# A change to a kernel

A Trainium2 kernel in raw Bass. Each change is traced through the code before it is run; then its result is given, and at the end why.

## The inputs

The reference program's inputs, by name, type and shape:

~~~text
x: float32 [2, 256, 128]
ctx_1024: float32 [2, 512, 128]
L0_xattn_Wq: float32 [128, 128]
L0_xattn_bq: float32 [128]
L0_xattn_Wk: float32 [128, 128]
L0_xattn_bk: float32 [128]
L0_xattn_Wv: float32 [128, 128]
L0_xattn_bv: float32 [128]
L0_xattn_Wo: float32 [128, 128]
L0_xattn_bo: float32 [128]
L0_ffn_w_red: float32 [128, 16]
L0_ffn_wg: float32 [8, 16]
L0_ffn_w1: float32 [8, 128, 512]
L0_ffn_b1: float32 [8, 512]
L0_ffn_w2: float32 [8, 512, 128]
L0_ffn_b2: float32 [8, 128]
L1_xattn_wq: float32 [128, 128]
L1_xattn_wk: float32 [64, 128]
L1_xattn_wv: float32 [64, 128]
L1_xattn_wo: float32 [128, 128]
L1_xattn_ln_gamma: float32 [128]
L1_xattn_ln_beta: float32 [128]
L1_ffn_router_W: float32 [128, 15]
L1_ffn_router_b: float32 [15]
L1_ffn_sW1: float32 [128, 128]
L1_ffn_sb1: float32 [128]
L1_ffn_sW2: float32 [128, 128]
L1_ffn_sb2: float32 [128]
L1_ffn_eW1: float32 [15, 128, 128]
L1_ffn_eb1: float32 [15, 128]
L1_ffn_eW2: float32 [15, 128, 128]
L1_ffn_eb2: float32 [15, 128]
~~~

## The kernel

This version passes the check below. Parts that the changes do not touch are left out, as marked.

~~~python
from contextlib import ExitStack
import numpy as np
import concourse.bass as bass
from concourse import mybir
F32 = mybir.dt.float32
BF16 = mybir.dt.bfloat16
U32 = mybir.dt.uint32
ALU = mybir.AluOpType
ACT = mybir.ActivationFunctionType
AX = mybir.AxisListType.X
P = 128
D = 128
B = 2
R = 2
NQ = R * P
NK = 512
KT = NK // P
H = 16
DH = D // H
NG = H // 4
E0, F0, GD = 8, 512, 16
FC = F0 // P
E1 = 15
TOP = 3
QSCALE = float(1.0 / np.sqrt(DH))
LN_EPS = 1e-5
MAGIC = 1.5 * 2.0 ** 23
TWO_ONES = float(np.array([0x3F803F80], np.uint32).view(np.float32)[0])
LOWEST = -3.0e38
MARK = 3.0e38
K_PART = (0, 1, 2, 0, 1, 0)
Q_PART = (0, 0, 0, 1, 1, 2)
K_RUNS = ((0, 3, 0, True), (3, 2, 0, True), (5, 1, 0, True))
Q_RUNS = ((0, 3, 0, False), (3, 2, 1, False), (5, 1, 2, False))
SHIFT_ROW = 8 * len(K_PART)
def value_head(layer, s):
    a, p = divmod(s, 8)
    return 2 * p + a if layer == 0 else 2 * (p // 2) + a
def key_group(layer, s):
    return s % 8 if layer == 0 else (s % 8) // 2
def build_schedule():
    steps = []
    def attention(layer, first, last, extra):
        g0, g1 = 8 * layer, 8 * layer + 8
        for g in range(first, last):
            for i in range(4):
                if i == 1 and g0 <= g + 1 < g1:
                    steps.append(("max_rows", g + 1))
                if g0 <= g + 2 < g1:
                    steps.append(("scores", g + 2, i))
                if g0 <= g < g1:
                    steps.append(("exp", g, i))
                if g0 <= g - 1 < g1:
                    steps.append(("values", g - 1, i))
                steps.extend(extra.get((g, i), []))
    steps += [("stats", "q0", 0), ("norm", "q0", 0), ("ctx_turn", 0), ("w0_turn",), ("turn", "q0", 0), ("kproj", 0, 0),
              ("qproj", 0, 0), ("kstack", 0, 0), ("qstack", 0, 0), ("load_w1",), ("load_small",), ("ctx_turn", 1), ("stats", "q0", 1),
              ("norm", "q0", 1), ("bulk",), ("turn", "q0", 1), ("vproj", 0, 0), ("kproj", 0, 1), ("qproj", 0, 1),
              ("kstack", 0, 1), ("qstack", 0, 1)]
    attention(0, -2, 9, {
        (-2, 0): [("vproj", 0, 1)],
        (0, 1): [("ctx_measure",)],
        (0, 2): [("load_expert", 0)],
        (0, 3): [("ctx_quant",)],
        (1, 1): [("w1_measure",)],
        (1, 2): [("load_expert", 1)],
        (1, 3): [("w1_quant",), ("bias_turn",)],
        (2, 1): [("wg_norm",), ("w1_turn",)],
        (2, 2): [("ctxq_turn", 0), ("load_expert", 2)],
        (2, 3): [("ctxq_turn", 1)],
        (3, 0): [("kproj", 1, 0)],
        (3, 1): [("vproj", 1, 0)],
        (3, 2): [("kproj", 1, 1), ("kstack", 1, 0), ("load_expert", 3)],
        (3, 3): [("vproj", 1, 1)],
        (4, 1): [("kstack", 1, 1)],
        (4, 2): [("load_expert", 4)],
        (4, 3): [("load_expert", 5)],
        (5, 0): [("out_turn", 0, 0)],
        (5, 1): [("att_turn", 0, 0)],
        (5, 2): [("out_proj", 0, 0), ("stats", "f0", 0)],
        (5, 3): [("norm", "f0", 0), ("load_expert", 6)],
        (6, 0): [("turn", "f0", 0), ("load_expert", 7)],
        (6, 1): [("red0", 0)],
        (6, 2): [("logits0", 0)],
        (6, 3): [("gate_exp0", 0)],
        (7, 0): [("pick0", 0)],
    })
    def experts0(b, extra):
        for e in range(-1, E0):
            for q in range(2):
                if e + 1 < E0:
                    steps.append(("hidden0", b, e + 1, q))
                if e >= 0:
                    steps.append(("output0", b, e, q))
                steps.extend(extra.get((e, q), []))
    experts0(0, {
        (-1, 1): [("out_turn", 0, 1)],
        (0, 0): [("att_turn", 0, 1)],
        (0, 1): [("out_proj", 0, 1), ("stats", "f0", 1)],
        (1, 0): [("norm", "f0", 1)],
        (1, 1): [("turn", "f0", 1)],
        (2, 0): [("red0", 1)],
        (2, 1): [("logits0", 1)],
        (3, 0): [("pick0", 1)],
    })
    early = {
        (0, 0): [("end0", 0), ("stats", "q1", 0)],
        (0, 1): [("norm", "q1", 0)],
        (1, 0): [("quant", "q1", 0)],
        (1, 1): [("turn", "q1", 0)],
        (2, 0): [("qproj", 1, 0), ("qstack", 1, 0)],
    }
    for n in range(6):
        early.setdefault((4 + (n + 1) // 2, (n + 1) % 2), []).append(("scores", 8 + n // 4, n % 4))
    early[6, 1].append(("gate_exp0", 1))
    experts0(1, early)
    steps += [("end0", 1), ("stats", "q1", 1), ("max_rows", 8), ("scores", 9, 2), ("norm", "q1", 1), ("scores", 9, 3),
              ("quant", "q1", 1)]
    attention(1, 8, 17, {
        (8, 0): [("turn", "q1", 1)],
        (8, 1): [("qproj", 1, 1)],
        (8, 3): [("qstack", 1, 1)],
        (13, 0): [("out_turn", 1, 0), ("stats", "o1", 0)],
        (13, 1): [("norm", "o1", 0)],
        (13, 2): [("quant", "o1", 0)],
        (13, 3): [("att_turn", 1, 0)],
        (14, 0): [("out_proj", 1, 0), ("stats", "f1", 0)],
        (14, 1): [("norm", "f1", 0)],
        (14, 2): [("turn", "f1", 0)],
        (14, 3): [("logits1", 0)],
        (15, 1): [("pick1", 0)],
    })
    def experts1(b, extra):
        for e in range(-2, E1 + 1):
            if e + 2 <= E1:
                steps.append(("hidden1", b, e + 2))
            if e >= 0:
                steps.append(("output1", b, e, 0))
                steps.append(("output1", b, e, 1))
            steps.extend(extra.get(e, []))
        steps.append(("store", b))
# ... lines 142 to 154 left out
SCHEDULE = build_schedule()
X_FILLS = {
# ... lines 157 to 163 left out
X_COUNT = {}
# ... lines 165 to 169 left out
ORDER = {}
for _s in SCHEDULE:
    ORDER.setdefault(_s[0], []).append(_s)
def nth(*step):
    return ORDER[step[0]].index(step) + 1
def transformer(nc, x, ctx, Wq, bq, Wk, bk, Wv, bv, Wo, bo, w_red, wg, w1, b1, w2, b2, wq1, wk1, wv1, wo1,
                gamma, beta, rW, rb, sW1, sb1, sW2, sb2, eW1, eb1, eW2, eb2, out):
    with ExitStack() as stack:
        def sb(name, shape, dt=F32):
            return stack.enter_context(nc.sbuf_tensor(name, shape, dt))
        def sem(name):
            return stack.enter_context(nc.semaphore(name))
# ... lines 182 to 191 left out
        gamma_b = sb("gamma_b", [P, D])
        beta_b = sb("beta_b", [P, D])
# ... lines 194 to 197 left out
        hn = sb("hn", [P, B, R, D])
# ... lines 199 to 203 left out
        mv = sb("mv", [P, R, 2])
        vareps = sb("vareps", [P, R])
        rstd = sb("rstd", [P, R])
        sumsq = sb("sumsq", [P, R])
# ... lines 208 to 214 left out
        junk = sb("junk", [P, R, D])
# ... lines 216 to 234 left out
        K = [sb("K0", [P, B, 8, NK], BF16), sb("K1", [P, B, 4, NK], BF16)]
        Q = [sb(f"Q{n}", [P, B, H, NQ], BF16) for n in range(2)]
        V = [sb("V0", [P, B, KT, H, 32]), sb("V1", [P, B, KT, 8, 32])]
# ... lines 238 to 283 left out
        k_dram = [[nc.dram_tensor(f"k_dram{n}{b}", [6, 2, 64 // (n + 1), NK], BF16, kind="Internal").ap() for b in range(B)]
                  for n in range(2)]
        q_dram = [[nc.dram_tensor(f"q_dram{n}{b}", [6, 2, 64, NQ], BF16, kind="Internal").ap() for b in range(B)]
                  for n in range(2)]
        SA = [stack.enter_context(nc.psum_tensor(f"SA{n}", [P, 512], F32)) for n in range(2)]
        SB = [stack.enter_context(nc.psum_tensor(f"SB{n}", [P, 512], F32)) for n in range(2)]
        OB = stack.enter_context(nc.psum_tensor("OB", [P, 512], F32))
        MB = stack.enter_context(nc.psum_tensor("MB", [P, 512], F32))
        X = [stack.enter_context(nc.psum_tensor(f"X{n}", [P, 512], F32)) for n in range(2)]
        YB = [OB, MB]
        Y1 = [OB, MB, SA[0], SA[1]]
        in_x, in_ctx, in_w0, in_bias0 = [sem("in_x0"), sem("in_x1")], [sem("in_ctx0"), sem("in_ctx1")], sem("in_w0"), sem("in_bias0")
        in_bo, in_gb, in_w1n = sem("in_bo"), sem("in_gb"), sem("in_w1n")
# ... lines 297 to 304 left out
        s_kp, s_qp = sem("s_kp"), sem("s_qp")
# ... lines 306 to 308 left out
        s_qst = [[sem(f"s_qst{n}{b}") for b in range(B)] for n in range(2)]
        s_stats, s_rstd, s_norm, s_sq, s_rms, s_quant = (sem("s_stats"), sem("s_rstd"), sem("s_norm"), sem("s_sq"),
                                                         sem("s_rms"), sem("s_quant"))
        s_xres, s_bqs = sem("s_xres"), sem("s_bqs")
# ... lines 313 to 320 left out
        s_v, s_p = sem("s_v"), sem("s_p")
        GQ = 8 * 2
        stage_in = {"q0": xin, "f0": x1, "q1": x2, "o1": att, "f1": x3}
        def fill_view(t):
            return t.rearrange("p g k -> p (g k)").bitcast(F32)
        def xread(bank, *step):
            return x_read[bank], X_COUNT[bank, step]
        def split_group(g):
            return g // 8, g % 8 // NG, g % NG
        def split(engine, then, full, rest, parts, done):
            then(engine.tensor_copy(parts[:, 0, :], full))
            then(engine.tensor_tensor(rest, full, parts[:, 0, :], ALU.subtract))
            then(engine.tensor_copy(parts[:, 1, :], rest))
            engine.tensor_tensor(parts[:, 2, :], rest, parts[:, 1, :], ALU.subtract).then_inc(done, 1)
        block = stack.enter_context(nc.Block())
        @block.sync
        def _(sp):
            sp.dma_start(xin[:, 0, :, :], x[0].rearrange("(r p) d -> p r d", p=P)).then_inc(in_x[0], 16)
            for b in range(B):
                sp.dma_start(cx[:, b * KT:(b + 1) * KT, :], ctx[b].rearrange("(k p) d -> p k d", p=P)).then_inc(in_ctx[b], 16)
                if b == 0:
                    sp.dma_start(xin[:, 1, :, :], x[1].rearrange("(r p) d -> p r d", p=P)).then_inc(in_x[1], 16)
            def write_blocks(parts, runs, dram, written):
                rows, _, cols = parts.shape
                for j, m, part, rising in runs:
                    src = parts[:, part:part + m, :] if rising else parts[:, part:part + 1, :].broadcast_to([rows, m, cols])
                    sp.dma_start(dram[j:j + m].rearrange("m a r c -> (a r) m c"), src).then_inc(written, 16)
            def read_stack(dst, dram, done):
                for a in range(2):
                    sp.dma_start(dst(a)[64 * a:64 * a + SHIFT_ROW].rearrange("r s c -> r (s c)"),
                                 dram[:, a].rearrange("j (d s) c -> j d (s c)", d=DH)).then_inc(done, 16)
            for step in SCHEDULE:
                kind = step[0]
                if kind == "kproj":
                    _, n, b = step
                    sp.wait_ge(s_kp, nth(*step))
                    write_blocks(kp[0:P // (n + 1), :, :], K_RUNS, k_dram[n][b], s_kwr[n][b])
                elif kind == "qproj":
                    _, n, b = step
                    sp.wait_ge(s_qp, nth(*step))
                    write_blocks(qp[:, :, :], Q_RUNS, q_dram[n][b], s_qwr[n][b])
                elif kind == "kstack":
                    _, n, b = step
                    sp.wait_ge(s_kwr[n][b], 16 * len(K_RUNS))
                    if (n, b) == (0, 0):
                        sp.wait_ge(s_const, 1)
                    else:
                        sp.wait_ge(s_pfill, 2 if n == 0 else 5)
                    read_stack(lambda a: K[n][:, b, :, :], k_dram[n][b], s_kst[n][b])
                elif kind == "qstack":
                    _, n, b = step
                    sp.wait_ge(s_qwr[n][b], 16 * len(Q_RUNS))
                    if (n, b) == (0, 0):
                        sp.wait_ge(s_const, 4)
                    else:
                        sp.wait_ge(s_pfill, 3 if n == 0 else 6)
                    read_stack(lambda a: Q[n][:, b, 8 * a:8 * a + 8, :], q_dram[n][b], s_qst[n][b])
                elif kind == "load_w1":
                    sp.dma_start(w1n[:, 0, :], wq1).then_inc(in_w1n, 16)
                    sp.dma_start(w1n[0:64, 1, :], wk1).then_inc(in_w1n, 16)
                    sp.dma_start(w1n[64:128, 1, :], wv1).then_inc(in_w1n, 16)
                    sp.dma_start(w1n[:, 2, :], wo1).then_inc(in_w1n, 16)
                elif kind == "load_small":
                    sp.dma_start(b1r[:, :], b1.rearrange("e (c f) -> (e c) f", c=FC)).then_inc(in_route, 16)
                    sp.dma_start(b2r[:, :], b2).then_inc(in_route, 16)
# ... lines 386 to 391 left out
                    sp.dma_start(rWs[:, :], rW).then_inc(in_route, 16)
                    sp.dma_start(gamma_b[:, :], gamma.rearrange("(o d) -> o d", o=1).broadcast_to([P, D])).then_inc(in_gb, 16)
                    sp.dma_start(beta_b[:, :], beta.rearrange("(o d) -> o d", o=1).broadcast_to([P, D])).then_inc(in_gb, 16)
                    sp.dma_start(rb_b[:, :], rb.rearrange("(o d) -> o d", o=1).broadcast_to([P, E1])).then_inc(in_gb, 16)
                elif kind == "load_expert":
                    e = step[1]
                    sp.dma_start(w1s[:, e, :], w1[e]).then_inc(in_f0, 16)
# ... lines 399 to 417 left out
        def _(pool):
            count = [0]
            def then(ins):
                count[0] += 1
                ins.then_inc(s_p, 1)
                pool.wait_ge(s_p, count[0])
# ... lines 424 to 433 left out
            for step in SCHEDULE:
                kind = step[0]
                if kind == "stats":
                    _, stage, b = step
                    pool.wait_ge(s_stats, nth(*step))
                    then(pool.tensor_scalar(vareps[:, :], mv[:, :, 1], 1.0, LN_EPS, ALU.mult, ALU.add))
                    pool.tensor_tensor(rstd[:, :], vareps[:, :], expo[:, 0:R], ALU.pow).then_inc(s_rstd, 1)
                elif kind == "norm" and step[1] in ("q1", "o1"):
                    pool.wait_ge(s_sq, NORMQ.index(step) + 1)
                    then(pool.tensor_scalar(ms[:, :], sumsq[:, :], 1.0 / D, 1e-6, ALU.mult, ALU.add))
                    pool.tensor_tensor(rms[:, :], ms[:, :], expo[:, 0:R], ALU.pow).then_inc(s_rms, 1)
# ... lines 445 to 497 left out
        def _(act):
            for n, w in enumerate((Wk, Wq, Wv, Wo)):
                act.dma_start(w0n[:, n, :], w).then_inc(in_w0, 16)
            for step in SCHEDULE:
# ... lines 502 to 506 left out
                elif kind == "ctxq_turn":
                    c = step[1]
                    act.wait_ge(x_full[c], X_COUNT[c, step])
                    act.wait_ge(*xread(1, "vproj", 0, 1))
                    act.wait_ge(*xread(0, "kproj", 0, 1))
                    act.activation(ctxT[:, c * NK:(c + 1) * NK], X[c][:, :], ACT.Copy).then_inc(x_read[c], 1)
                elif kind == "kproj":
# ... lines 514 to 517 left out
                    if nth(*step) > 1:
                        act.wait_ge(s_kp, nth(*step) - 1)
                    rows = P // (n + 1)
                    if n == 0:
                        act.activation(kf[:, :], X[0][:, :], ACT.Identity, bias=bias3[:, 1:2]).then_inc(x_read[0], 1)
                    else:
                        act.activation(kf[0:rows, :], X[0][0:rows, :], ACT.Copy).then_inc(x_read[0], 1)
                elif kind == "qproj":
                    _, n, b = step
                    act.wait_ge(x_full[1], X_COUNT[1, step])
                    if nth(*step) > 1:
                        act.wait_ge(s_qp, nth(*step) - 1)
                    if n == 0:
                        act.wait_ge(s_bqs, 1)
                        act.activation(qf[:, :], X[1][:, 0:NQ], ACT.Identity, bias=bqs[:, :], scale=QSCALE).then_inc(x_read[1], 1)
                    else:
                        act.activation(qf[:, :], X[1][:, 0:NQ], ACT.Copy, scale=QSCALE).then_inc(x_read[1], 1)
                elif kind == "vproj":
                    _, n, b = step
                    heads = H // (n + 1)
                    act.wait_ge(x_full[1], X_COUNT[1, step])
                    act.wait_ge(s_pfill, (1, 4)[b] if n == 0 else 7)
                    act.activation(V[n][:, b].rearrange("p k h c -> p (k h) c")[:, :, 0:DH],
                                   X[1][:, 0:KT * heads * DH].rearrange("p (n c) -> p n c", c=DH),
# ... lines 542 to 548 left out
                elif kind == "exp":
                    _, g, i = step
                    if i == 0 and g >= 2:
                        act.wait_ge(s_ob_full, g - 1)
                    if i == 0 and g in (8, 9):
                        act.wait_ge(s_y0_full, B * E0 * R)
                    for u in range(2):
                        n = 8 * g + 2 * i + u
                        act.wait_ge(s_sb_full, n + 1)
                        act.activation(prob[:, g % 2, i, 2 * u:2 * u + 2, :].rearrange("p k q -> p (k q)"), SB[u][:, :],
                                       ACT.Exp).then_inc(s_exp, 1)
                elif kind == "values" and step[2] == KT - 1:
                    g = step[1]
                    act.wait_ge(s_ob_full, g + 1)
                    if g % NG == 0 and g:
                        n, b, _ = split_group(g - 1)
                        act.wait_ge(x_full[1], X_COUNT[1, ("out_turn", n, b)])
                    act.activation(oT[:, g % NG, :], OB[:, 0:NQ], ACT.Copy).then_inc(s_ob_read, 1)
                elif kind == "gate_exp0":
                    b = step[1]
                    act.wait_ge(s_gate, LOGITS0[b])
                    for r in range(R):
                        act.activation(ge0[:, b, r, :], lgk0[:, b, r, :], ACT.Exp, bias=ntop0[:, b, r:r + 1],
                                       accum_out=gsum0[:, b, r:r + 1]).then_inc(s_pick, 1)
                elif kind == "logits1":
                    b = step[1]
                    act.wait_ge(s_gate, LOGITS1[b])
                    for r in range(R):
                        act.activation(ge1[:, r, :], lg1[:, r, 0:E1], ACT.Exp, bias=ntop1[:, r:r + 1],
                                       accum_out=gsum1[:, r:r + 1]).then_inc(s_pick, 1)
                elif kind == "hidden0":
                    _, b, e, q = step
                    if b == 0 and e < 2 and q == 0:
                        act.wait_ge(s_ob_full, 8)
                    if (b, e, q) == (0, 0, 0):
                        act.wait_ge(*xread(0, "bias_turn"))
                    n = b * E0 + e
# ... lines 586 to 602 left out
        def _(dve):
            count = [0]
            def then(ins):
                count[0] += 1
                ins.then_inc(s_v, 1)
                dve.wait_ge(s_v, count[0])
# ... lines 609 to 621 left out
            for step in SCHEDULE:
                kind = step[0]
                if kind == "w0_turn":
# ... lines 625 to 630 left out
                    dve.tensor_scalar(bqs[:, :], bias3[:, 0:1], QSCALE, None, ALU.mult).then_inc(s_bqs, 1)
                elif kind == "stats":
                    _, stage, b = step
                    src = stage_in[stage]
                    if stage == "q0":
                        dve.wait_ge(in_x[b], 16)
                    elif stage == "q1":
                        dve.wait_ge(s_end0, b + 1)
                    elif stage == "o1":
                        dve.wait_ge(*xread(1, "out_turn", 1, b))
                    else:
                        dve.wait_ge(*xread(1, "out_proj", int(stage == "f1"), b))
                    for r in range(R):
                        last = dve.bn_stats(bst[:, r, :], src[:, b, r, :])
                    then(last)
                    for r in range(R):
                        last = dve.bn_aggr(mv[:, r, :], bst[:, r, :])
                    last.then_inc(s_stats, 1)
                elif kind == "norm":
                    _, stage, b = step
                    src = stage_in[stage]
                    dve.wait_ge(s_rstd, nth("stats", stage, b))
                    for r in range(R):
                        last = dve.tensor_scalar(hn[:, b, r, :], src[:, b, r, :], mv[:, r, 0:1], rstd[:, r:r + 1],
                                                 ALU.subtract, ALU.mult)
                    if stage in ("q0", "f0", "f1"):
                        last.then_inc(s_norm, 1)
                        continue
                    then(last)
                    if stage == "o1":
                        dve.wait_ge(in_gb, 48)
                        for r in range(R):
                            last = dve.tensor_tensor(hn[:, b, r, :], hn[:, b, r, :], gamma_b[:, :], ALU.mult)
                        then(last)
                        for r in range(R):
                            last = dve.tensor_tensor(hn[:, b, r, :], hn[:, b, r, :], beta_b[:, :], ALU.add)
                        then(last)
                    for r in range(R):
                        last = dve.tensor_tensor_reduce(junk[:, r, :], hn[:, b, r, :], hn[:, b, r, :], 1.0, 0.0, ALU.mult,
                                                        ALU.add, sumsq[:, r:r + 1])
                    last.then_inc(s_sq, 1)
                    then(dve.tensor_reduce(amax[:, :], hn[:, b, :, :], AX, ALU.max, apply_absolute_value=True))
                elif kind == "quant":
                    _, stage, b = step
                    dve.wait_ge(s_rms, nth(*step))
                    then(dve.tensor_tensor(mxn[:, :], amax[:, :], rms[:, :], ALU.mult))
                    then(dve.tensor_scalar(mxn[:, :], mxn[:, :], 1e-5, None, ALU.max))
                    then(dve.reciprocal(inv[:, :], mxn[:, :]))
                    dve.tensor_scalar(dq[:, :], mxn[:, :], 1.0 / 127.0, None, ALU.mult)
                    then(dve.scalar_tensor_tensor(qs[:, :], inv[:, :], 127.0, rms[:, :], ALU.mult, ALU.mult))
                    for r in range(R):
                        last = dve.tensor_scalar(hn[:, b, r, :], hn[:, b, r, :], qs[:, r:r + 1], MAGIC, ALU.mult, ALU.add)
                    then(last)
                    for r in range(R):
                        last = dve.tensor_scalar(hn[:, b, r, :], hn[:, b, r, :], -MAGIC, dq[:, r:r + 1], ALU.add, ALU.mult)
                    last.then_inc(s_quant, 1)
                elif kind == "turn":
                    _, stage, b = step
                    dve.wait_ge(x_full[0], X_COUNT[0, step])
                    dve.tensor_copy(hT[:, b, :], X[0][:, 0:NQ]).then_inc(x_read[0], 1)
                elif kind == "kproj" and step[1] == 0:
                    _, n, b = step
                    rows = P // (n + 1)
                    dve.wait_ge(*xread(0, *step))
                    if nth(*step) > 1:
                        pn, pb = ((0, 0), (0, 1), (1, 0))[nth(*step) - 2]
                        dve.wait_ge(s_kwr[pn][pb], 48)
                    split(dve, then, kf[0:rows, :], kr[0:rows, :], kp[0:rows, :, :], s_kp)
                elif kind == "qproj":
                    _, n, b = step
                    dve.wait_ge(*xread(1, *step))
                    if nth(*step) > 1:
                        pn, pb = ((0, 0), (0, 1), (1, 0))[nth(*step) - 2]
                        dve.wait_ge(s_qwr[pn][pb], 48)
                    split(dve, then, qf[:, :], qr[:, :], qp[:, :, :], s_qp)
                elif kind == "scores":
                    _, g, i = step
                    for r in range(R):
                        n = 8 * g + 2 * i + r
                        if i == 0 and g >= 2:
                            dve.wait_ge(s_mb_full, g - 1)
                        dve.wait_ge(s_sa_full, n + 1)
                        dve.tensor_reduce(mx[:, g % 2, r, i:i + 1], SA[r][:, :], AX, ALU.max).then_inc(s_sa_max, 1)
                elif kind == "bias_turn":
# ... lines 715 to 717 left out
                    dve.wait_ge(in_route, 16 * 9)
                    dve.tensor_tensor_reduce(wgsq[:, :], wgn[:, :], wgn[:, :], 1.0, 0.0, ALU.mult, ALU.add,
                                             wgs[:, 0:1]).then_inc(s_wgsq, 1)
                elif kind == "ctx_measure":
# ... lines 722 to 737 left out
                elif kind == "w1_measure":
                    dve.wait_ge(in_w1n, 64)
                    dve.tensor_reduce(wsum[:, :], w1n[:, :, :], AX, ALU.add, apply_absolute_value=True).then_inc(s_wabs, 1)
                    dve.wait_ge(x_full[1], X_COUNT[1, step])
                    for n, size in enumerate((D * D, D * D // 2, D * D)):
# ... lines 743 to 776 left out
                elif kind == "att_turn":
                    _, n, b = step
                    dve.wait_ge(x_full[0], X_COUNT[0, step])
                    if n == 0:
                        dve.tensor_scalar(attT[:, b, :], X[0][:, 0:NQ], bias3[:, 2:3], None, ALU.add).then_inc(x_read[0], 1)
                    else:
                        dve.tensor_copy(attT[:, b, :], X[0][:, 0:NQ]).then_inc(x_read[0], 1)
                elif kind == "out_proj":
# ... lines 785 to 789 left out
                    dve.tensor_tensor(dst[:, b].rearrange("p r d -> p (r d)"), X[1][:, 0:NQ],
                                      res[:, b].rearrange("p r d -> p (r d)"), ALU.add).then_inc(x_read[1], 1)
                elif kind == "red0":
                    b = step[1]
# ... lines 794 to 818 left out
                elif kind == "output0":
# ... lines 820 to 826 left out
                    dve.scalar_tensor_tensor(acc[:, b, r, :], YB[r][:, 0:D], oh0[:, b, r, e:e + 1], acc[:, b, r, :],
                                             ALU.mult, ALU.add).then_inc(s_y0, 1)
                elif kind == "end0":
                    b = step[1]
                    dve.wait_ge(s_pick, GATE_EXP0[b] + R)
                    dve.wait_ge(s_y0, (b + 1) * E0 * R)
                    then(dve.reciprocal(score0[:, b, :], gsum0[:, b, :]))
# ... lines 834 to 837 left out
                elif kind == "logits1":
                    b = step[1]
                    dve.wait_ge(x_full[1], X_COUNT[1, step])
                    dve.tensor_tensor(lg1[:, :, 0:E1], X[1][:, 0:R * E1].rearrange("p (r e) -> p r e", r=R),
                                      rb_b[:, :].unsqueeze(1).broadcast_to([P, R, E1]), ALU.add).then_inc(x_read[1], 1)
                    dve.wait_ge(*xread(1, *step))
                    for r in range(R):
# ... lines 845 to 852 left out
                elif kind == "pick1":
                    b = step[1]
                    dve.wait_ge(s_pick, EXP1[b])
                    then(dve.reciprocal(rsum1[:, :], gsum1[:, :]))
                    for r in range(R):
# ... lines 858 to 863 left out
                    dve.tensor_tensor(acc[:, b].rearrange("p r d -> p (r d)"), X[1][:, 0:NQ],
                                      x3[:, b].rearrange("p r d -> p (r d)"), ALU.add).then_inc(x_read[1], 1)
                elif kind == "output1":
                    _, b, e, r = step
# ... lines 868 to 873 left out
                    dve.scalar_tensor_tensor(acc[:, b, r, :], Y1[n // R % 4][:, r * D:(r + 1) * D], cw[:, b, r, e:e + 1], acc[:, b, r, :],
                                             ALU.mult, ALU.add).then_inc(s_y1, 1)
        @block.tensor
        def _(pe):
            pe.wait_ge(s_ident, 2)
            pe.wait_ge(s_const, 3)
            def fill(bank, step):
                n = X_COUNT[bank, step]
                if n > 1:
                    pe.wait_ge(x_read[bank], n - 1)
            for step in SCHEDULE:
                kind = step[0]
                if kind == "ctx_turn" or kind == "ctxq_turn":
                    c = step[1]
                    src = cx if kind == "ctx_turn" else csq
                    fill(c, step)
                    if kind == "ctx_turn":
                        pe.wait_ge(in_ctx[c], 16)
                    else:
                        pe.wait_ge(s_cq, 1)
                    for k in range(KT):
                        last = pe.transpose(X[c][:, k * P:(k + 1) * P], src[:, c * KT + k, :], ident[:, :])
                    last.then_inc(x_full[c], 1)
                elif kind == "w0_turn":
# ... lines 898 to 902 left out
                elif kind == "w1_measure":
                    fill(1, step)
                    pe.wait_ge(s_wabs, 1)
                    for n in range(3):
                        last = pe.matmul(X[1][:, n:n + 1], (halves if n == 1 else ones)[:, :], wsum[:, n:n + 1],
                                         start=True, stop=True)
                    last.then_inc(x_full[1], 1)
                elif kind == "w1_turn":
                    fill(1, step)
                    pe.wait_ge(s_wtern, 1)
                    for n in range(3):
                        pe.transpose(X[1][:, n * D:(n + 1) * D], w1t[:, n, :], ident[:, :])
                    pe.wait_ge(s_wgn, 1)
                    pe.transpose(X[1][0:GD, 3 * D:3 * D + E0], wgn[:, :], ident[0:E0, 0:E0]).then_inc(x_full[1], 1)
                elif kind == "bias_turn":
                    fill(0, step)
                    pe.wait_ge(in_route, 16 * 9)
                    pe.transpose(X[0][:, 0:E0 * FC], b1r[:, :], ident[0:E0 * FC, 0:E0 * FC])
                    pe.transpose(X[0][:, 64:64 + E1 + 1], e1r[:, :], ident[0:E1 + 1, 0:E1 + 1]).then_inc(x_full[0], 1)
                elif kind == "turn":
                    _, stage, b = step
                    fill(0, step)
                    if stage in ("q0", "f0", "f1"):
                        pe.wait_ge(s_norm, NORM.index(("norm", stage, b)) + 1)
                    else:
                        pe.wait_ge(s_quant, nth("quant", stage, b))
                    for r in range(R):
                        last = pe.transpose(X[0][:, r * P:(r + 1) * P], hn[:, b, r, :], ident[:, :])
                    last.then_inc(x_full[0], 1)
                elif kind == "kproj":
                    _, n, b = step
                    fill(0, step)
                    pe.wait_ge(*xread(1, ("w0_turn", "w1_turn")[n]))
                    pe.wait_ge(*xread(b, ("ctx_turn", "ctxq_turn")[n], b))
                    rows = P // (n + 1)
                    pe.matmul(X[0][0:rows, :], wT[n][:, 0, 0:rows], ctxT[:, b * NK:(b + 1) * NK],
                              start=True, stop=True).then_inc(x_full[0], 1)
                elif kind == "vproj":
                    _, n, b = step
                    fill(1, step)
                    pe.wait_ge(*xread(b, ("ctx_turn", "ctxq_turn")[n], b))
                    w = D // (n + 1)
                    for k in range(KT):
                        last = pe.matmul(X[1][:, k * w:(k + 1) * w], ctxT[:, b * NK + k * P:b * NK + (k + 1) * P],
                                         wT[n][:, 2, 0:w], start=True, stop=True)
                    last.then_inc(x_full[1], 1)
                elif kind == "qproj":
                    _, n, b = step
                    fill(1, step)
                    pe.wait_ge(*xread(0, "turn", ("q0", "q1")[n], b))
                    pe.matmul(X[1][:, 0:NQ], wT[n][:, 1, :], hT[:, b, :], start=True, stop=True).then_inc(x_full[1], 1)
                elif kind == "scores":
                    _, gg, i = step
                    n, b, g = split_group(gg)
                    if i == 0 and g == 0:
                        pe.wait_ge(s_kst[n][b], 16 * 2)
                        pe.wait_ge(s_qst[n][b], 16 * 2)
# ... lines 960 to 994 left out
                elif kind == "values":
                    _, gg, kt = step
                    n, b, g = split_group(gg)
                    if kt == 0:
                        pe.wait_ge(s_exp, 8 * (gg + 1))
                        pe.wait_ge(*xread(1, "vproj", n, b))
                        if gg:
                            pe.wait_ge(s_ob_read, gg)
# ... lines 1003 to 1017 left out
                elif kind == "att_turn":
# ... lines 1019 to 1022 left out
                    else:
                        pe.wait_ge(s_quant, nth("quant", "o1", b))
                    for r in range(R):
                        last = pe.transpose(X[0][:, r * P:(r + 1) * P], (att, hn)[n][:, b, r, :], ident[:, :])
# ... lines 1027 to 1035 left out
                elif kind == "red0":
                    b = step[1]
                    fill(0, step)
                    pe.wait_ge(*xread(0, "turn", "f0", b))
                    pe.matmul(X[0][0:GD, 0:NQ], wreds[:, :], hT[:, b, :], start=True, stop=True).then_inc(x_full[0], 1)
                elif kind == "logits0":
                    b = step[1]
                    fill(1, step)
                    pe.wait_ge(*xread(0, "red0", b))
                    for r in range(R):
                        last = pe.matmul(X[1][:, r * E0:(r + 1) * E0], redT[:, r * P:(r + 1) * P], wgT[:, :], start=True, stop=True)
                    last.then_inc(x_full[1], 1)
                elif kind == "pick0":
                    b = step[1]
                    fill(0, step)
                    pe.wait_ge(s_cw, CW_AT["logits0", b])
                    for r in range(R):
                        last = pe.transpose(X[0][0:E0, r * P:(r + 1) * P], oh0[:, b, r, :], ident[:, :])
# ... lines 1054 to 1071 left out
                elif kind == "output0":
# ... lines 1073 to 1083 left out
                    last.then_inc(s_y0_full, 1)
                elif kind == "logits1":
                    b = step[1]
                    fill(1, step)
                    pe.wait_ge(*xread(0, "turn", "f1", b))
                    for r in range(R):
                        last = pe.matmul(X[1][:, r * E1:(r + 1) * E1], hT[:, b, r * P:(r + 1) * P], rWs[:, :], start=True, stop=True)
                    last.then_inc(x_full[1], 1)
                elif kind == "pick1":
                    b = step[1]
                    fill(0, step)
                    pe.wait_ge(s_cw, CW_AT["pick1", b])
                    for r in range(R):
                        last = pe.transpose(X[0][0:E1 + 1, r * P:(r + 1) * P], cw[:, b, r, :], ident[:, :])
# ... lines 1098 to 1110 left out
                        pe.wait_ge(s_h1, n - 1)
                    pe.matmul(SB[n % 2][:, 0:NQ], e1w[:, e, :], hT[:, b, :], start=True, stop=True).then_inc(s_h1_full, 1)
                elif kind == "output1":
                    _, b, e, r = step
                    n = b * (E1 + 1) + e
                    pe.wait_ge(s_h1, n + 1)
                    if n == 0 and r == 0:
                        pe.wait_ge(s_ob_read, GQ)
                        pe.wait_ge(s_mb_read, GQ)
                    if n == 2 and r == 0:
                        pe.wait_ge(s_sa_max, 8 * GQ)
                    if n >= 4 and r == 0:
                        pe.wait_ge(s_y1, R * (n - 3))
                    pe.matmul(Y1[n % 4][:, r * D:(r + 1) * D], hid1[:, n % 4, r * P:(r + 1) * P], e2w[:, e, :],
                              start=True, stop=True).then_inc(s_y1_full, 1)
def _counts():
    gate, pick, cws = 0, 0, 0
    logits0, logits1, gexp0, exp1, cw_at = {}, {}, {}, {}, {}
    norm, normq = [], []
    for s in SCHEDULE:
        if s[0] == "norm":
            (norm if s[1] in ("q0", "f0", "f1") else normq).append(s)
        if s[0] in ("logits0", "logits1"):
            gate += 1
            (logits0 if s[0] == "logits0" else logits1)[s[1]] = gate
        if s[0] == "gate_exp0":
            gexp0[s[1]] = pick
            pick += R
        if s[0] == "logits1":
            pick += R
            exp1[s[1]] = pick
        if s[0] in ("logits0", "pick1"):
            cws += 1
            cw_at[s[0], s[1]] = cws
    return logits0, logits1, gexp0, exp1, cw_at, norm, normq
LOGITS0, LOGITS1, GATE_EXP0, EXP1, CW_AT, NORM, NORMQ = _counts()
_INS = ["x", "ctx_1024", "L0_xattn_Wq", "L0_xattn_bq", "L0_xattn_Wk", "L0_xattn_bk", "L0_xattn_Wv", "L0_xattn_bv",
        "L0_xattn_Wo", "L0_xattn_bo", "L0_ffn_w_red", "L0_ffn_wg", "L0_ffn_w1", "L0_ffn_b1", "L0_ffn_w2", "L0_ffn_b2",
        "L1_xattn_wq", "L1_xattn_wk", "L1_xattn_wv", "L1_xattn_wo", "L1_xattn_ln_gamma", "L1_xattn_ln_beta",
        "L1_ffn_router_W", "L1_ffn_router_b", "L1_ffn_sW1", "L1_ffn_sb1", "L1_ffn_sW2", "L1_ffn_sb2",
        "L1_ffn_eW1", "L1_ffn_eb1", "L1_ffn_eW2", "L1_ffn_eb2"]
def kernel(**inputs):
    import concourse.bacc as _bacc
    from concourse.bass_utils import run_bass_kernel_spmd as _run
    nc = _bacc.Bacc("TRN2", target_bir_lowering=False, num_devices=1)
    arrays, args = {}, []
    for name in _INS:
        a = np.ascontiguousarray(inputs[name])
        arrays[f"in_{name}_dram"] = a
        args.append(nc.dram_tensor(f"in_{name}_dram", a.shape, mybir.dt.from_np(a.dtype), kind="ExternalInput").ap())
    args.append(nc.dram_tensor("out_0_dram", (B, NQ, D), F32, kind="ExternalOutput").ap())
    transformer(nc, *args)
    r = _run(nc, [arrays], core_ids=[0])
    return r.results[0]["out_0_dram"]
~~~

## The check

Each version is built for the chip and then run in the instruction-level simulator with its race detector on. The run must end, and the outputs must be finite and agree with the reference within bounds. A version can fail by a data race, a semaphore race, a deadlock, NaN or inf, wrong values, a read of memory that it has not written, or a refusal by the build. The simulator fills memory that was never written with NaN and refuses most reads of bytes that still belong to an earlier tile. The race detector takes semaphore waits and drains, with what follows from them, as order. Queue order serves between TensorE's matmuls and transposes, except in the row-tile case below; on another engine it does not order a compute instruction's write after an earlier compute instruction's read, whatever the distance. It also counts as data races, when nothing orders them, two engines on one PSUM bank and 32-partition quadrant, reads included; two matmuls from different row tiles of one tiling mode into one bank and quadrant; and two Pool instructions in which different Q7 cores both read or both write the same 16 partitions, the cores being counted from each operand's start partition. A wait on an engine's compute instruction covers its earlier compute instructions. Most reads of SBUF or PSUM bytes last written under another tensor's name are refused, padding included.

## Change 1, to the kernel above

~~~diff
--- before.py
+++ after.py
@@ -54,8 +54,8 @@
                     steps.append(("values", g - 1, i))
                 steps.extend(extra.get((g, i), []))
     steps += [("stats", "q0", 0), ("norm", "q0", 0), ("ctx_turn", 0), ("w0_turn",), ("turn", "q0", 0), ("kproj", 0, 0),
-              ("qproj", 0, 0), ("kstack", 0, 0), ("qstack", 0, 0), ("load_w1",), ("load_small",), ("ctx_turn", 1), ("stats", "q0", 1),
-              ("norm", "q0", 1), ("bulk",), ("turn", "q0", 1), ("vproj", 0, 0), ("kproj", 0, 1), ("qproj", 0, 1),
+              ("kwrite", 0, 0), ("qproj", 0, 0), ("kstack", 0, 0), ("qstack", 0, 0), ("load_w1",), ("load_small",), ("ctx_turn", 1), ("stats", "q0", 1),
+              ("norm", "q0", 1), ("bulk",), ("turn", "q0", 1), ("vproj", 0, 0), ("kproj", 0, 1), ("kwrite", 0, 1), ("qproj", 0, 1),
               ("kstack", 0, 1), ("qstack", 0, 1)]
     attention(0, -2, 9, {
         (-2, 0): [("vproj", 0, 1)],
@@ -69,18 +69,17 @@
         (2, 2): [("ctxq_turn", 0), ("load_expert", 2)],
         (2, 3): [("ctxq_turn", 1)],
         (3, 0): [("kproj", 1, 0)],
-        (3, 1): [("vproj", 1, 0)],
-        (3, 2): [("kproj", 1, 1), ("kstack", 1, 0), ("load_expert", 3)],
-        (3, 3): [("vproj", 1, 1)],
-        (4, 1): [("kstack", 1, 1)],
-        (4, 2): [("load_expert", 4)],
-        (4, 3): [("load_expert", 5)],
+        (3, 1): [("vproj", 1, 0), ("load_expert", 3)],
+        (3, 3): [("vproj", 1, 1), ("load_expert", 4)],
+        (4, 1): [("kwrite", 1, 0)],
+        (4, 2): [("kproj", 1, 1)],
+        (4, 3): [("kstack", 1, 0), ("load_expert", 5)],
         (5, 0): [("out_turn", 0, 0)],
         (5, 1): [("att_turn", 0, 0)],
-        (5, 2): [("out_proj", 0, 0), ("stats", "f0", 0)],
+        (5, 2): [("out_proj", 0, 0), ("stats", "f0", 0), ("kwrite", 1, 1)],
         (5, 3): [("norm", "f0", 0), ("load_expert", 6)],
         (6, 0): [("turn", "f0", 0), ("load_expert", 7)],
-        (6, 1): [("red0", 0)],
+        (6, 1): [("red0", 0), ("kstack", 1, 1)],
         (6, 2): [("logits0", 0)],
         (6, 3): [("gate_exp0", 0)],
         (7, 0): [("pick0", 0)],
@@ -351,9 +350,9 @@
                                  dram[:, a].rearrange("j (d s) c -> j d (s c)", d=DH)).then_inc(done, 16)
             for step in SCHEDULE:
                 kind = step[0]
-                if kind == "kproj":
-                    _, n, b = step
-                    sp.wait_ge(s_kp, nth(*step))
+                if kind == "kwrite":
+                    _, n, b = step
+                    sp.wait_ge(s_kp, nth("kproj", n, b))
                     write_blocks(kp[0:P // (n + 1), :, :], K_RUNS, k_dram[n][b], s_kwr[n][b])
                 elif kind == "qproj":
                     _, n, b = step
@@ -564,6 +563,12 @@
                         n, b, _ = split_group(g - 1)
                         act.wait_ge(x_full[1], X_COUNT[1, ("out_turn", n, b)])
                     act.activation(oT[:, g % NG, :], OB[:, 0:NQ], ACT.Copy).then_inc(s_ob_read, 1)
+                elif kind == "norm" and step[1] in ("q1", "o1"):
+                    b = step[2]
+                    act.wait_ge(s_norm, nth(*step))
+                    for r in range(R):
+                        last = act.activation(junk[:, r, :], hn[:, b, r, :], ACT.Square, accum_out=sumsq[:, r:r + 1])
+                    last.then_inc(s_sq, 1)
                 elif kind == "gate_exp0":
                     b = step[1]
                     act.wait_ge(s_gate, LOGITS0[b])
@@ -649,26 +654,25 @@
                 elif kind == "norm":
                     _, stage, b = step
                     src = stage_in[stage]
-                    dve.wait_ge(s_rstd, nth("stats", stage, b))
-                    for r in range(R):
-                        last = dve.tensor_scalar(hn[:, b, r, :], src[:, b, r, :], mv[:, r, 0:1], rstd[:, r:r + 1],
-                                                 ALU.subtract, ALU.mult)
-                    if stage in ("q0", "f0", "f1"):
-                        last.then_inc(s_norm, 1)
-                        continue
-                    then(last)
                     if stage == "o1":
                         dve.wait_ge(in_gb, 48)
+                        dve.wait_ge(s_stats, nth("stats", stage, b))
                         for r in range(R):
-                            last = dve.tensor_tensor(hn[:, b, r, :], hn[:, b, r, :], gamma_b[:, :], ALU.mult)
+                            last = dve.scalar_tensor_tensor(hn[:, b, r, :], src[:, b, r, :], mv[:, r, 0:1], gamma_b[:, :],
+                                                            ALU.subtract, ALU.mult)
                         then(last)
-                        for r in range(R):
-                            last = dve.tensor_tensor(hn[:, b, r, :], hn[:, b, r, :], beta_b[:, :], ALU.add)
-                        then(last)
-                    for r in range(R):
-                        last = dve.tensor_tensor_reduce(junk[:, r, :], hn[:, b, r, :], hn[:, b, r, :], 1.0, 0.0, ALU.mult,
-                                                        ALU.add, sumsq[:, r:r + 1])
-                    last.then_inc(s_sq, 1)
+                    dve.wait_ge(s_rstd, nth("stats", stage, b))
+                    for r in range(R):
+                        if stage == "o1":
+                            last = dve.scalar_tensor_tensor(hn[:, b, r, :], hn[:, b, r, :], rstd[:, r:r + 1], beta_b[:, :],
+                                                            ALU.mult, ALU.add)
+                        else:
+                            last = dve.tensor_scalar(hn[:, b, r, :], src[:, b, r, :], mv[:, r, 0:1], rstd[:, r:r + 1],
+                                                     ALU.subtract, ALU.mult)
+                    last.then_inc(s_norm, 1)
+                    if stage in ("q0", "f0", "f1"):
+                        continue
+                    dve.wait_ge(s_norm, nth(*step))
                     then(dve.tensor_reduce(amax[:, :], hn[:, b, :, :], AX, ALU.max, apply_absolute_value=True))
                 elif kind == "quant":
                     _, stage, b = step
@@ -923,7 +927,7 @@
                     _, stage, b = step
                     fill(0, step)
                     if stage in ("q0", "f0", "f1"):
-                        pe.wait_ge(s_norm, NORM.index(("norm", stage, b)) + 1)
+                        pe.wait_ge(s_norm, nth("norm", stage, b))
                     else:
                         pe.wait_ge(s_quant, nth("quant", stage, b))
                     for r in range(R):
@@ -1126,10 +1130,11 @@
 def _counts():
     gate, pick, cws = 0, 0, 0
     logits0, logits1, gexp0, exp1, cw_at = {}, {}, {}, {}, {}
-    norm, normq = [], []
+    normq = []
     for s in SCHEDULE:
         if s[0] == "norm":
-            (norm if s[1] in ("q0", "f0", "f1") else normq).append(s)
+            if s[1] in ("q1", "o1"):
+                normq.append(s)
         if s[0] in ("logits0", "logits1"):
             gate += 1
             (logits0 if s[0] == "logits0" else logits1)[s[1]] = gate
@@ -1142,8 +1147,8 @@
         if s[0] in ("logits0", "pick1"):
             cws += 1
             cw_at[s[0], s[1]] = cws
-    return logits0, logits1, gexp0, exp1, cw_at, norm, normq
-LOGITS0, LOGITS1, GATE_EXP0, EXP1, CW_AT, NORM, NORMQ = _counts()
+    return logits0, logits1, gexp0, exp1, cw_at, normq
+LOGITS0, LOGITS1, GATE_EXP0, EXP1, CW_AT, NORMQ = _counts()
 _INS = ["x", "ctx_1024", "L0_xattn_Wq", "L0_xattn_bq", "L0_xattn_Wk", "L0_xattn_bk", "L0_xattn_Wv", "L0_xattn_bv",
         "L0_xattn_Wo", "L0_xattn_bo", "L0_ffn_w_red", "L0_ffn_wg", "L0_ffn_w1", "L0_ffn_b1", "L0_ffn_w2", "L0_ffn_b2",
         "L1_xattn_wq", "L1_xattn_wk", "L1_xattn_wv", "L1_xattn_wo", "L1_xattn_ln_gamma", "L1_xattn_ln_beta",
~~~

### Trace

1. Hunks in order.
(a) Preamble schedule: `("kwrite", 0, 0)` and `("kwrite", 0, 1)` follow their `kproj`.
(b) Layer 0 attention extras: `kproj 1 1` moves from (3,2) to (4,2). `kwrite 1 0` is at (4,1), `kstack 1 0` at (4,3), `kwrite 1 1` at (5,2), `kstack 1 1` at (6,1). `load_expert` 3 and 4 move to (3,1) and (3,3). This touches bank X[0], kf, kp, `s_kp`, `s_kwr`, `s_kst`.
(c) SP writes kp to DRAM at `kwrite`.
(d) ACT gets a `norm` branch: Square of hn into junk, accumulating into sumsq, incrementing `s_sq`.
(e) DVE `norm`: fused form for o1, no sum of squares, `s_norm` for every stage, then amax.
(f) PE `turn` waits `nth("norm", stage, b)`.
(g), (h) `_counts` drops `norm`, and `NORM` disappears. `build_schedule`, the X tables and Pool's kproj branch are partly or wholly left out.

2. Does SP wait for the right split? `s_kp` counts kproj (0,0), (0,1), (1,0), (1,1) as 1, 2, 3, 4. `pe`, ACT and the split walk the same order. `sp.wait_ge(s_kp, nth("kproj", n, b))` gives 1, 2, 3, 4. The name `kwrite` never enters `nth`, so its own position does not matter. DVE's second split waits `s_kwr[0][0]` at 48, three DMAs of 16, all issued at `kwrite 0 0`, before `kproj 0 1`. The guard that kp is reused only after it has been read therefore still has a producer.

3. Can the late write at (4,1) lock the layer 1 projections? SP needs `s_kp` at 3, from the split of kproj (1,0) at (3,0). Between them on SP stand expert loads, whose printed start is a bare `dma_start`, and `max_rows` steps. ACT's kproj (1,1) at (4,2) waits `s_kp` at `nth(*step) - 1` = 3, which also ends the reads of kf. If Pool's unseen branch waits `s_kwr[1][0]` at 48, SP has issued those DMAs at (4,1), one step earlier than (4,2). Nothing in this ring points forward.

4. Do the stack reads still follow the writes? `kstack 1 0` at (4,3) waits `s_kwr[1][0]` at 48 and `s_pfill` at 5. `kstack 1 1` at (6,1) follows `kwrite 1 1` at (5,2) and waits its own full 48. ACT's vproj (1,0) at (3,1) already needs `s_pfill` at 7, so 5 does not depend on a later step. PE reads K[1] only behind `pe.wait_ge(s_kst[n][b], 16 * 2)`. For b = 0 that is scores group 8, during the second expert pass; for b = 1 group 12. Both come after the new positions. The ready values are full counts, as the Trainium skill's DMA page requires for landed data.

5. Bank X[0]: kproj (1,1) now falls after `ctxq_turn` and kproj (1,0), before att_turn (0,0) at (5,1). PE's `fill` waits for the reader of every previous fill, and ACT reads `X[0][0:rows, :]` with the matching increment. Its input, the second half of ctxT, is written at ctxq_turn 1 at (2,3), and kproj waits `xread(b, "ctxq_turn", b)`. vproj (1,1) on X[1] is now earlier than kproj (1,1), and has the same ctxT wait. If the X table is counted in schedule order, as its name and uses suggest, the numbers follow; its lines are left out.

6. Expert loads keep the order 0 to 7. Only their positions against other steps change, so a wait counted on `in_f0` meets the same sequence.

7. Numbering of `s_norm`: DVE now increments once for each of q0, f0, q1, o1, f1 per batch. The schedule begins q0 0, q0 1, f0 0, f0 1, q1 0, q1 1, so q1 0 is 5. PE's `nth("norm", stage, b)` counts the same list, and only DVE increments, in order. Would f1 have broken under the old index? The old one omitted q1 and o1 and would have been too small; the PE line was changed with it. `NORMQ` still counts q1 and o1 for Pool's `s_sq`: first is 1, matching one increment per ACT branch.

8. DVE o1 arithmetic and order. `s_stats` is awaited before mv is read, and the last `bn_aggr` carries it, so both rows are covered. The first loop gives (src - mean) * gamma; `then(last)` completes it. After `s_rstd`, the second loop gives hn * rstd + beta. The product equals the old normalisation times gamma plus beta, up to rounding. Operands are SBUF tensors starting at partition 0 with [P,1] scalars. `in_gb` at 48 is three DMAs, as printed.

9. Is the first write of hn now too early, since it precedes `s_rstd`? The previous reader of hn[:, b] is PE's q1 `turn`; DVE's own `turn` copy waited for that `x_full[0]`. ACT's q1 Square read is finished through `s_sq`, Pool's `s_rms`, and DVE's quant wait. Neither relies on `s_rstd`.

10. ACT Square reads hn after `act.wait_ge(s_norm, nth(*step))`; the increment sits on the last normalising instruction, covering r = 0 and 1. DVE meanwhile only reads hn for amax, after its own wait on `s_norm`, so two reads overlap. The next write to hn is in quant, behind `s_rms`. Pool reaches that increment only after `s_sq`, which is on the second Square and covers the first. The write after the read is ordered.

11. sumsq and junk on a second trip, q1 0 to q1 1. Pool's read of sumsq completes by `then` before `s_rms`; DVE's quant q1 0 waits it; norm q1 1 then raises `s_norm` to 6, which ACT awaits. So both the Pool read and ACT's own previous writes of junk and sumsq are ordered before the new ones. Earlier DVE uses of junk, if any in left-out lines, would also lie under `s_norm`; later ones cannot be checked. Does the accumulator start afresh? gsum1 is reused for b = 0 and 1 with `accum_out` in passing code and no clear is printed there, and the Trainium skill's activation table page describes a sum along the free dimension. Square appears among the shipped functions.

12. mv, rstd and amax. Pool reads mv before `s_rstd`, which DVE awaits before the next stats. DVE's o1 reads of mv end at `then(last)`, its q1 reads at `dve.wait_ge(s_norm, nth(*step))`. Pool rewrites rstd only after a later `s_stats`. amax is read in a quant instruction closed by `then` before the next norm.

13. Could ACT's new wait block a step DVE needs? At norm q1 0, (0,1) of the second expert pass, DVE needs outputs whose hidden steps come earlier, end0 0, and Pool's rstd. At q1 1, `end0 1` needs gate_exp0 1, scheduled at (6,1), already on ACT. At (13,1), stats o1 needs out_turn (1,0) from (13,0), whose oT copies ended at group 12. Pool's wait on `s_sq` is after its stats step. No arrow points to a later printed step; the b = 1 positions for o1 are left out.

14. Weighing: no fault appears in printed lines. The riskiest new access is ACT's read of hn beside DVE's in-place quant, closed by `dve.wait_ge(s_rms, nth(*step))` through Pool's `s_sq` wait. Remaining doubt lies in left-out users of `junk` or `NORM` and Pool's kproj branch. The forecast is a pass.

Verdict before the run: it passes the check (chance of passing: 86 in 100).

### Result

The version passed the check.

## Why change 1 passed

A near version failed with a data race:

~~~text
RaceCondition: Single-core race (core 0)
READ(mv) without proper synchronization with prior op WRITE(mv) which is DVE instruction #336, but this READ is only synchronized with DVE instructions through #335.
Prior Instruction I-1685 : DVE BNStatsAggregate wait:S[s_v]>=58 out=[dt.float32@mv_set:[[4, 128], [1, 2]]] in=[dt.float32@bst_set:[[12, 128], [1, 6]]] 
[cut]
~~~

From that version to this one:

~~~diff
--- before.py
+++ after.py
@@ -657,4 +657,5 @@
                     if stage == "o1":
                         dve.wait_ge(in_gb, 48)
+                        dve.wait_ge(s_stats, nth("stats", stage, b))
                         for r in range(R):
                             last = dve.scalar_tensor_tensor(hn[:, b, r, :], src[:, b, r, :], mv[:, r, 0:1], gamma_b[:, :],
~~~

The easiest place to break was stage "o1" in DVE's `norm`. The fused `scalar_tensor_tensor(..., mv[:, r, 0:1], gamma_b[:, :], ...)` now reads `mv` before `dve.wait_ge(s_rstd, ...)`. In the kernel before the change every such read came after that wait, and Pool raises `s_rstd` only after `pool.wait_ge(s_stats, nth(*step))`, so both `bn_aggr` writes were covered.

The moved read keeps its order through `dve.wait_ge(s_stats, nth("stats", stage, b))`, because `last.then_inc(s_stats, 1)` sits on the second `bn_aggr` and a wait on an engine's compute instruction covers its earlier compute instructions.

The near version differs only by that line. It had `in_gb`, a DMA count, and the `s_v` wait after `bn_stats`. Its message names a `BNStatsAggregate` write of `mv`, #336, with the read synchronized only through #335. The attached wait `S[s_v]>=58` makes that likely the first `bn_aggr`, and the reader likely the first fused instruction; the message names no reader.

The deciding rule is the check's: waits and drains make order, and among compute instructions queue order serves only between TensorE's matmuls and transposes, the row-tile case apart. The VectorE page also asks for a semaphore on a same-engine read after write, but reports that one intervening DVE op removed the stale read. Here at least one stands between each `bn_aggr` and its reader, and for b = 0 the two reductions of `scores` (15, 1) stand there as well, so harm on a chip is not shown.

The trace in hindsight. The forecast was right. Step 8 decided it: it ties the early `mv` read to `s_stats` on the last `bn_aggr`, covering both rows. Steps 7 and 10 close the `s_norm` numbering and ACT's new read.

Step 13 is false in "whose oT copies ended at group 12": `out_turn 1 0` takes groups 8 to 11, so the last copy is group 11's, made in iteration 12 of `attention`. Step 14 ranks the `hn` read as riskiest, whereas the near run broke on `mv`.

Steps 5, 6, 11 and 13 rested partly on left-out lines, step 3 on a supposed Pool branch. The pass settles for the simulator the doubts about left-out users of `junk` and `NORM`, Pool's kproj branch and the accumulator's start.

To carry over. When a fused operation moves a read of a statistic ahead of a cross-engine wait, check whether that wait was also what ordered the read after the same engine's write, and find the wait that now does so.
